# A change to a kernel

A Trainium2 kernel in raw Bass. Each change is traced through the code before it is run; then its result is given, and at the end why.

## The inputs

The reference program's inputs, by name, type and shape:

~~~text
L0_attn_x: float32 [16, 512, 256]
L0_attn_qkv_w: float32 [256, 768]
L0_attn_qkv_b: float32 [768]
L0_attn_rq_w: float32 [256, 64]
L0_attn_rq_b: float32 [64]
L0_attn_rkv_w: float32 [256, 128]
L0_attn_rkv_b: float32 [128]
L0_attn_rout_w: float32 [64, 256]
L0_attn_rout_b: float32 [256]
L0_attn_out_w: float32 [256, 256]
L0_attn_out_b: float32 [256]
L0_attn_gl_w: float32 [16, 1]
L0_attn_gr_w: float32 [16, 1]
L0_ffn_gate_w: float32 [8, 256]
L0_ffn_w_gate: float32 [8, 256, 352]
L0_ffn_w_up: float32 [8, 256, 352]
L0_ffn_w_down: float32 [8, 352, 256]
L0_ffn_sw_gate: float32 [256, 704]
L0_ffn_sw_up: float32 [256, 704]
L0_ffn_sw_down: float32 [704, 256]
~~~

## The kernel

This version passes the check below. Parts that the changes do not touch are left out, as marked.

~~~python
import concourse.bass as bass
from concourse import mybir
from contextlib import ExitStack
class Steps:
    def __init__(self, sem, per, before=0):
        self.sem, self.per, self.before, self.at, self.done = sem, per, before, 0, None
    def begin(self, seq):
        self.seq, self.at = seq, 0
    def next(self):
        self.at += 1
        return self.sem, self.before + self.seq * self.per + self.at
    def end(self):
        assert self.at == self.per, (self.at, self.per)
class Banks:
    def __init__(self, uses, full, free):
        self.where = {name: (b, k) for b, names in enumerate(uses) for k, name in enumerate(names)}
        self.per = [len(names) for names in uses]
        self.fulls, self.frees = full, free
    def bank(self, name):
        return self.where[name][0]
    def full(self, name):
        return self.fulls[self.bank(name)]
# ... lines 23 to 33 left out
    def filled(self, seq, name):
        b, k = self.where[name]
        return self.fulls[b], seq * self.per[b] + k + 1
def sandwich_kernel(nc, x, qkv_w, qkv_b, rq_w, rq_b, rkv_w, rkv_b, rout_w, rout_b, out_w, out_b, gl_w, gr_w,
                    gate_w, w_gate, w_up, w_down, sw_gate, sw_up, sw_down, out):
    f32, f32r, i32 = mybir.dt.float32, mybir.dt.float32r, mybir.dt.int32
    ALU, ACT, AX = mybir.AluOpType, mybir.ActivationFunctionType, mybir.AxisListType
    P = 128
    SEQS, S, D = x.shape
    T = S // P
    C = D // P
    HEADS, HD = 16, D // 16
    G, HG = 4, 4
    PAD = P // HG
# ... lines 48 to 53 stand in the diff
    LC = S // LAT
    DA = D + HEADS
    E, F = w_gate.shape[0], w_gate.shape[2]
    FS = sw_gate.shape[1]
    SCALE = HD ** -0.5
    AHEAD = 5
    EPS, NEG, TINY = 1e-5, -1e30, 1e-30
    RSQRT_SEED = 0x5F3759DF
    SETUP_STEPS, NORM_STEPS, LATENT_STEPS, TAIL_STEPS, RESIDUAL_STEPS = 12, 14, 5, 25, 28
    ROUTE_STEPS, END_STEPS, WEIGHT_STEPS, LAST_STEPS = 20, 26, 18, 19
    x1_dram = nc.dram_tensor("x1_scratch", (SEQS, S, D), f32, kind="Internal").ap()
    xn2_dram = nc.dram_tensor("xn2_scratch", (SEQS, S, D), f32, kind="Internal").ap()
    with ExitStack() as ctx:
        def sem(name):
            return ctx.enter_context(nc.semaphore(name))
        psum = [ctx.enter_context(nc.psum_tensor(f"bank{b}", [P, 512], f32)) for b in range(8)]
        ident = ctx.enter_context(nc.sbuf_tensor("ident", [P, P], f32))
        attention = ExitStack()
        with attention:
            def sb(name, shape, dt=f32):
                return attention.enter_context(nc.sbuf_tensor(name, shape, dt))
# ... lines 75 to 89 left out
            brv = sb("brv", [P, LAT])
            bout = sb("bout", [P, D])
            gl = sb("gl", [P, HD])
            gr = sb("gr", [P, HD])
            ones = sb("ones", [1, S])
            mask_window = sb("mask_window", [P, WIN])
            mask_first = sb("mask_first", [P, P])
            lat_add = sb("lat_add", [P, T, LAT])
            rk_mask = sb("rk_mask", [P, LH, LAT])
            rv_mask = sb("rv_mask", [P, 2, LAT])
            x_in = sb("x_in", [P, T, D])
            x_res = sb("x_res", [P, T, D])
            xn = sb("xn", [P, T, D])
            xT_h = sb("xT_h", [P, C, S], f32r)
# ... lines 104 to 110 stand in the diff
            maxT = sb("maxT", [HG, G, S], f32r)
            prob = sb("prob", [P, 4, 2, WIN])
            pvT = sb("pvT", [P, G, S])
            pool = sb("pool", [P, C, LAT])
            pool2 = sb("pool2", [P, C, 2, LAT])
            rqT = sb("rqT", [P, S])
            rk_t = sb("rk_t", [P, LAT])
            rkD = sb("rkD", [P, LH, LAT])
            rv_t = sb("rv_t", [P, LAT])
            rvD = sb("rvD", [P, 2, LAT])
            lat = sb("lat", [P, T, LH, LAT])
            lat_s = sb("lat_s", [P, 3, T, LH])
            latpT = sb("latpT", [P, 2, S])
            latT = sb("latT", [P, S])
            mixed = sb("mixed", [P, 2, D])
            gate_s = sb("gate_s", [P, 2, 6, HEADS])
            mixT_h = sb("mixT_h", [P, 2, C, P], f32r)
            mixT_l = sb("mixT_l", [P, 2, C, P], f32r)
            att = sb("att", [P, T, D])
            stats = sb("stats", [P, 3, T, 6])
            mv = sb("mv", [P, 3, T, 2])
            rstd = sb("rstd", [P, 3, 3, T])
            wqk_f = pvT[:, 0:2, :].rearrange("p g s -> p (g s)").rearrange("p (j c n) -> p j c n", j=2, c=C)
            x_res_flat = x_res[:, :, :].rearrange("p t d -> p (t d)")
            wv_f = x_res_flat[:, 0:C * DA].rearrange("p (c n) -> p c n", c=C)
# ... lines 136 to 141 stand in the diff
            spread = [sem(f"spread{x}") for x in range(HALVES)]
            max_placed = [sem(f"max_placed{g}") for g in range(G)]
            prob_ready, prob_used, pv_read = sem("prob_ready"), sem("prob_used"), sem("pv_read")
            pool_ready, rv_ready = sem("pool_ready"), sem("rv_ready")
            lat_max, lat_exp, lat_ready = sem("lat_max"), sem("lat_exp"), sem("lat_ready")
            exp_written = sem("exp_written")
            z_ready, sig_exp, mixTh_ready = sem("z_ready"), sem("sig_exp"), sem("mixTh_ready")
            x1_ready, xn2_ready, stored = sem("x1_ready"), sem("xn2_ready"), sem("stored")
            step_setup, step_front, step_mid, step_tail, step_residual = (
                sem("step_setup"), sem("step_front"), sem("step_mid"), sem("step_tail"), sem("step_residual"))
            order = (["xT0", "xT1", "k0", "q0", "k1", "q1", "v0", "v1", "v2", "v3",
                      "rq", "rk", "rv", "m0", "ls0", "ls1", "m1", "m2", "m3", "lT0", "lT1", "lo"])
            front = Banks([order[0::2], order[1::2]], [sem("front_full0"), sem("front_full1")],
# ... lines 155 to 158 left out
            scores = Banks([(smax + tail_s)[0::2], (smax + tail_s)[1::2]], [sem("score_full0"), sem("score_full1")],
# ... lines 160 to 163 left out
            keyed = Banks([(strans + tail_t)[0::2], (strans + tail_t)[1::2]], [sem("keyed_full0"), sem("keyed_full1")],
                          [sem("keyed_free0"), sem("keyed_free1")])
            KB = [psum[2], psum[3]]
# ... lines 167 to 169 left out
            loads = []
            for j in range(2):
                for c in range(C):
                    loads.append((wqk_f[:, j, c, :], qkv_w[c * P:(c + 1) * P, j * D:(j + 1) * D]))
                for half in range(HALVES):
                    first = j * D + half * P
                    loads.append((bqk[:, j, half:half + 1], qkv_b[first:first + P].rearrange("(h d a) -> d h a", d=HD, a=1)))
            for c in range(C):
                rows = slice(c * P, (c + 1) * P)
                loads.append((wv_f[:, c, 0:D], qkv_w[rows, 2 * D:3 * D]))
                loads.append((wout_f[:, c, :], out_w[rows, :]))
                loads.append((wrq_f[:, c, 0:LAT], rq_w[rows, :]))
                loads.append((wrk[:, c, 0:LAT], rkv_w[rows, 0:LAT]))
                loads.append((wrv[:, c, :], rkv_w[rows, LAT:2 * LAT]))
            loads.append((wrout[0:LAT, 0:D], rout_w))
            loads.append((wrout[LAT:LAT + 1, 0:D], rout_b.rearrange("(a n) -> a n", a=1)))
            loads.append((bv[:, 0:D], qkv_b[2 * D:3 * D].partition_broadcast(P)))
            loads.append((bout[:, :], out_b.partition_broadcast(P)))
            loads.append((gl[:, :], gl_w.rearrange("d a -> (d a)").partition_broadcast(P)))
            loads.append((gr[:, :], gr_w.rearrange("d a -> (d a)").partition_broadcast(P)))
            loads.append((brv[:, :], rkv_b[LAT:2 * LAT].partition_broadcast(P)))
# ... lines 191 to 204 stand in the diff
                        sp.wait_ge(xn_ready, i)
                        sp.dma_start(x_in[:, :, :], x[i].rearrange("(t p) d -> p t d", p=P)).then_inc(x_loaded, 16)
# ... lines 207 to 227 stand in the diff
                        sp.wait_ge(xn2_ready, i + 1)
                        sp.dma_start(xn2_dram[i].rearrange("(t p) d -> p t d", p=P), att[:, :, :]).then_inc(stored, 16)
                    def load_residual(i):
                        sp.wait_ge(stored, 32 * i)
                        sp.dma_start(x_res[:, :, :], x[i].rearrange("(t p) d -> p t d", p=P)).then_inc(xres_loaded, 16)
                    front_loads(0)
                    spread_keys(0)
                    load_residual(0)
                    front_loads(1)
                    place_max(0)
                    spread_keys(1)
                    with sp.Fori(0, SEQS - 2) as j:
                        front_loads(j + 2)
# ... lines 241 to 250 left out
                def _(pool_):
# ... lines 252 to 254 left out
                    e.memset(ones[:, :], 1.0).then_inc(zeroed, 1)
                    pool_.wait_ge(zeroed, 1)
                    parts = [latT[LAT:LAT + 1, :]]
                    for hp in range(2):
                        parts.append(rv_mask[0:LAT, hp, 32 * hp:32 * hp + HD])
                        parts.append(rv_mask[LAT:P, hp, 32 * hp + HD:32 * hp + 2 * HD])
# ... lines 261 to 263 left out
                    e.memset(v_sb[:, :, :, HD:HD + 1], 1.0)
# ... lines 265 to 274 left out
                    e.affine_select(out=mask_window[:, P:WIN], in_=mask_window[:, P:WIN], compare_op=ALU.is_gt, fill=NEG,
# ... lines 276 to 280 left out
                    e.affine_select(out=rk_mask[:, :, :], in_=rk_mask[:, :, :], compare_op=ALU.is_ge, fill=0.0,
                                    base=0, pattern=[[-HD, LH], [0, LAT]], channel_multiplier=1).then_inc(consts, 1)
                    pool_.wait_ge(consts, 2)
                    e.affine_select(out=rk_mask[:, :, :], in_=rk_mask[:, :, :], compare_op=ALU.is_ge, fill=0.0,
                                    base=HD - 1, pattern=[[HD, LH], [0, LAT]], channel_multiplier=-1).then_inc(consts, 1)
# ... lines 286 to 289 left out
                    def select(i):
                        n = 0
                        for g in range(G):
                            for b in range(T):
                                for hp in range(2):
                                    wait_alone(*keyed.read(i, f"T{g}{b}{hp}"))
# ... lines 296 to 298 left out
                                    if b < T - 1:
                                        after = prob[:, n % 4, :, P:WIN]
# ... lines 301 to 307 left out
                def _(act):
                    e = nc.scalar
                    def minus_max(i, g):
                        act.wait_ge(*front.filled(i, f"m{g}"))
                        act.wait_ge(max_placed[g], 16 * i)
                        e.activation(maxT[:, g, :], FB[front.bank(f"m{g}")][0:HG, :], ACT.Copy,
# ... lines 314 to 318 left out
                    def exps(i, g, b):
                        w = WIN if b < T - 1 else P
                        for hp in range(2):
                            n = (g * T + b) * 2 + hp
                            name = f"T{g}{b}{hp}"
                            act.wait_ge(*keyed.filled(i, name))
                            act.wait_ge(prob_used, 2 * G * T * i + max(n - 3, 0))
                            src = KB[keyed.bank(name)][:, :].rearrange("p (h q) -> p h q", h=2)
                            e.activation(prob[:, n % 4, :, 0:w], src[:, :, 0:w], ACT.Exp,
                                         scale=SCALE).then_inc(keyed.free(name), 1)
                    def keep_pv(i, g):
                        act.wait_ge(prob_used, 2 * T * (G * i + g + 1))
                        if g == 0:
                            act.wait_ge(*scores.all_filled(i, "pv3"))
                        e.activation(pvT[:, g, :], PV[g % 2][:, :], ACT.Copy).then_inc(pv_read, 1)
                    def mid(i, nxt):
# ... lines 335 to 338 left out
                        for g in range(G):
                            for b in range(T):
# ... lines 341 to 348 left out
                                if g == G - 1 and b == 0:
                                    for hp in range(2):
                                        act.wait_ge(*front.filled(i, f"lT{hp}"))
                                        e.activation(latpT[:, hp, :], FB[front.bank(f"lT{hp}")][:, :],
                                                     ACT.Copy).then_inc(front.free(f"lT{hp}"), 1)
                                if g == G - 1 and b == 2:
                                    act.wait_ge(*front.filled(i, "lo"))
                                    e.activation(latT[0:LAT, :], FB[front.bank("lo")][0:LAT, :],
                                                 ACT.Copy).then_inc(front.free("lo"), 1)
# ... lines 358 to 360 left out
                    def seam(prev, nxt):
                        for t in range(T + 1):
                            if nxt is not None and t < HALVES:
                                act.wait_ge(*front.filled(nxt, f"k{t}"))
                                act.wait_ge(spread[t], SPREAD * nxt)
                                e.activation(qk_h[:, 1, t, :], FB[front.bank(f"k{t}")][:, :], ACT.Identity,
                                             bias=bqk[:, 1, t:t + 1]).then_inc(kh_ready, 1)
                                act.wait_ge(*front.filled(nxt, f"q{t}"))
                                e.activation(qk_h[:, 0, t, :], FB[front.bank(f"q{t}")][:, :], ACT.Identity,
# ... lines 370 to 376 left out
                            if prev is not None and t >= 1:
                                u = t - 1
                                act.wait_ge(*scores.filled(prev, f"mix{u}"))
# ... lines 380 to 383 left out
                                e.activation(mixT_h[:, u % 2, :, :].rearrange("p c n -> p (c n)"),
                                             SB[scores.bank(f"mix{u}")][:, 0:D], ACT.Copy).then_inc(mixTh_ready, 1)
# ... lines 386 to 396 left out
                def _(dve):
# ... lines 398 to 402 left out
                        value = value if isinstance(value, int) else dve.to_reg(value)
                        dve.wait_ge(consts, 1)
                        dve.wait_ge(s, value)
                    def link(steps, op, alone=False):
                        s, value = steps.next()
                        op.then_inc(s, 1)
                        (wait_alone if alone else dve.wait_ge)(s, value)
                    def rsqrt(steps, k):
                        y, v, w = rstd[:, k, 0, :], rstd[:, k, 1, :], rstd[:, k, 2, :]
                        link(steps, e.tensor_scalar(v, mv[:, k, :, 1], EPS, None, ALU.add))
                        link(steps, e.tensor_scalar(w.bitcast(i32), v.bitcast(i32), 1, None, ALU.logical_shift_right))
                        link(steps, e.tensor_scalar(y.bitcast(i32), w.bitcast(i32), -1, RSQRT_SEED, ALU.mult, ALU.add))
                        for _ in range(3):
# ... lines 416 to 421 stand in the diff
                    for c in range(C):
                        link(setup, e.tensor_tensor(wtmp.rearrange("p (h d) -> p h d", d=HD),
                                                    wv_f[:, c, 0:D].rearrange("p (h d) -> p h d", d=HD),
                                                    gl[:, :].unsqueeze(1).to_broadcast([P, HEADS, HD]), ALU.mult))
                        link(setup, e.tensor_reduce(wv_f[:, c, D:DA], wtmp.rearrange("p (h d) -> p h d", d=HD), AX.X, ALU.add))
                    for tile, vec in ((bv, gl), (wrout, gr)):
                        link(setup, e.tensor_tensor(wtmp.rearrange("p (h d) -> p h d", d=HD),
                                                    tile[:, 0:D].rearrange("p (h d) -> p h d", d=HD),
                                                    vec[:, :].unsqueeze(1).to_broadcast([P, HEADS, HD]), ALU.mult))
                        link(setup, e.tensor_reduce(tile[:, D:DA], wtmp.rearrange("p (h d) -> p h d", d=HD), AX.X, ALU.add))
                    by_head = "p j c (x h d) -> p (j c x) d h"
                    by_dim = "p j c (x d h) -> p (j c x) d h"
                    qk_full = wqk_f.rearrange(by_head, x=HALVES, h=PER_HALF)
# ... lines 435 to 437 left out
                    for full, hi, lo in ((wv_f, wv_h, wv_l), (wrq_f, wrq_h, wrq_l), (wout_f, wout_h, wout_l)):
                        link(setup, e.tensor_copy(hi[:], full))
                        op = e.tensor_tensor(lo[:], full, hi[:].bitcast(f32), ALU.subtract)
# ... lines 441 to 463 left out
                        op.then_inc(xn_ready, 1)
                        norm1.end()
                    def maxima(i, g):
                        for b in range(T):
                            maxima_of(i, g, b)
                    def maxima_of(i, g, b):
                        for hp in range(2):
                            name = f"M{g}{b}{hp}"
                            wait_alone(*scores.filled(i, name))
                            for hh in range(2):
                                src = SB[scores.bank(name)][:, hh * WIN:(hh + 1) * WIN]
                                if b == 0:
                                    src, mask = src[:, P:WIN], mask_first[:, :]
# ... lines 477 to 483 stand in the diff
                        for n in range(2):
                            dve.wait_ge(*front.filled(i, f"ls{n}"))
                            op = e.tensor_tensor(lat[:, 2 * n:2 * n + 2, :, :],
                                                 FB[front.bank(f"ls{n}")][:, :].rearrange("p (t h l) -> p t h l", t=2, h=LH),
                                                 lat_add[:, 2 * n:2 * n + 2, :].unsqueeze(2).to_broadcast([P, 2, LH, LAT]), ALU.add)
                            op.then_inc(front.free(f"ls{n}"), 1)
                            dve.wait_ge(*front.read(i, f"ls{n}"))
                        flat = lat[:, :, :, :].rearrange("p t h l -> p (t h) l")
                        m = lat_s[:, 0, :, :].rearrange("p t h -> p (t h)")
                        link(latent, e.tensor_reduce(m, flat, AX.X, ALU.max))
                        link(latent, e.tensor_scalar(m, m, NEG / 2, None, ALU.max))
                        e.tensor_tensor(flat, flat, m.unsqueeze(2).to_broadcast([P, T * LH, LAT]), ALU.subtract).then_inc(lat_max, 1)
                    def latents_b(i):
# ... lines 497 to 502 left out
                        e.tensor_tensor(flat, flat, r.unsqueeze(2).to_broadcast([P, T * LH, LAT]), ALU.mult).then_inc(lat_ready, 1)
# ... lines 504 to 539 left out
                    def xT_low(i):
# ... lines 541 to 547 left out
                        op = e.tensor_scalar(pool2[:, :, :, :], pool[:, :, :].unsqueeze(2).to_broadcast([P, C, 2, LAT]),
                                             1.0 / LC, None, ALU.mult)
                        op.then_inc(pool_ready, 1)
                    def kq_low(i, half):
                        for name, ready, j in (("k", kh_ready, 1), ("q", qh_ready, 0)):
                            dve.wait_ge(ready, HALVES * i + half + 1)
                            e.scalar_tensor_tensor(qk_l[:, j, half, :], FB[front.bank(f"{name}{half}")][:, :], bqk[:, j, half:half + 1],
                                                   qk_h[:, j, half, :].bitcast(f32), ALU.add, ALU.subtract
                                                   ).then_inc(front.free(f"{name}{half}"), 1)
                    def values(i, t):
                        src = FB[front.bank(f"v{t}")]
                        dve.wait_ge(*front.filled(i, f"v{t}"))
                        e.tensor_tensor(v_sb[:, t, :, 0:HD], src[:, 0:D].rearrange("p (h d) -> p h d", d=HD),
                                        bv[:, 0:D].rearrange("p (h d) -> p h d", d=HD), ALU.add)
                        e.tensor_tensor(v_sb[:, t, :, HD + 1], src[:, D:DA], bv[:, D:DA], ALU.add).then_inc(front.free(f"v{t}"), 1)
                    def latent_keys(i):
# ... lines 564 to 566 left out
                        e.tensor_tensor(rkD[:, :, :], rk_mask[:, :, :], rk_t[:, :].unsqueeze(1).to_broadcast([P, LH, LAT]), ALU.mult)
# ... lines 568 to 570 left out
                        e.tensor_tensor(rvD[:, :, :], rv_mask[:, :, :], rv_t[:, :].unsqueeze(1).to_broadcast([P, 2, LAT]),
                                        ALU.mult).then_inc(rv_ready, 1)
                    def gate_in(i, t):
                        u = t % 2
                        a = SB[scores.bank(f"pv{t}")][:, :].rearrange("p (n w) -> p n w", w=PAD)
                        r = KB[keyed.bank(f"rem{t}")]
                        loc = mixed[:, u, :].rearrange("p (n d) -> p n d", d=HD)
                        dve.wait_ge(*scores.filled(i, f"pv{t}"))
                        link(gates, e.tensor_scalar(gate_s[:, u, 0, :], a[:, :, HD], TINY, None, ALU.max))
                        link(gates, e.reciprocal(gate_s[:, u, 1, :], gate_s[:, u, 0, :]))
                        link(gates, e.tensor_tensor(gate_s[:, u, 0, :], a[:, :, HD + 1], gate_s[:, u, 1, :], ALU.mult))
                        dve.wait_ge(*keyed.filled(i, f"rem{t}"))
                        e.tensor_tensor(gate_s[:, u, 2, :], r[:, D:DA], gate_s[:, u, 0, :], ALU.add).then_inc(z_ready, 1)
                        if t >= 2:
                            dve.wait_ge(*scores.filled(i, f"mix{t - 2}"))
                        e.tensor_tensor(loc, a[:, :, 0:HD], gate_s[:, u, 1, :].unsqueeze(2).to_broadcast([P, HEADS, HD]),
                                        ALU.mult).then_inc(scores.free(f"pv{t}"), 1)
                        dve.wait_ge(*scores.read(i, f"pv{t}"))
                        link(gates, e.tensor_tensor(mixed[:, u, :], mixed[:, u, :], r[:, 0:D], ALU.subtract))
                    def gate_out(i, t):
                        u = t % 2
                        loc = mixed[:, u, :].rearrange("p (n d) -> p n d", d=HD)
                        dve.wait_ge(sig_exp, T * i + t + 1)
                        link(gates, e.reciprocal(gate_s[:, u, 5, :], gate_s[:, u, 4, :]))
                        link(gates, e.tensor_tensor(loc, loc, gate_s[:, u, 5, :].unsqueeze(2).to_broadcast([P, HEADS, HD]), ALU.mult))
                        e.tensor_tensor(mixed[:, u, :], mixed[:, u, :], KB[keyed.bank(f"rem{t}")][:, 0:D],
                                        ALU.add).then_inc(keyed.free(f"rem{t}"), 1)
                    def mix_low(i, t):
                        dve.wait_ge(mixTh_ready, T * i + t + 1)
                        e.tensor_tensor(mixT_l[:, t % 2, :, :].rearrange("p c n -> p (c n)"), SB[scores.bank(f"mix{t}")][:, 0:D],
                                        mixT_h[:, t % 2, :, :].rearrange("p c n -> p (c n)").bitcast(f32),
                                        ALU.subtract).then_inc(scores.free(f"mix{t}"), 1)
# ... lines 603 to 676 left out
                    residual_stats(SEQS - 1)
                    residual_norm(SEQS - 1)
                @block.tensor
                def _(pe):
                    e = nc.tensor
                    def exact(out_, lh, ll, rh, rl, first, last):
                        e.matmul(out_, lh, rh, start=first, stop=False)
                        e.matmul(out_, lh, rl, start=False, stop=False)
                        return e.matmul(out_, ll, rh, start=False, stop=last)
                    def window(i, g, b):
                        lo, w = (P, P) if b == 0 else (0, WIN)
                        for hp in range(2):
                            name = f"M{g}{b}{hp}"
# ... lines 690 to 700 stand in the diff
                            window(i, g, b)
                    def spread_in(i, g):
                        if g % 2 == 0:
                            pe.wait_ge(spread[g // 2], SPREAD * (i + 1))
                    def turn_max(i, g):
                        name = f"m{g}"
                        for bank in range(2):
                            pe.wait_ge(*scores.read(i, f"M{g}{T - 1}{bank}"))
                        pe.wait_ge(*front.drained(i, name))
                        for b in range(T):
                            op = e.matmul(FB[front.bank(name)][0:HG, b * P:(b + 1) * P], row_max[:, g, b, :], ident[:, :],
                                          start=True, stop=True, is_transpose=True)
                        op.then_inc(front.full(name), 1)
                    def keyed_scores(i, g, b):
                        w = WIN if b < T - 1 else P
# ... lines 716 to 725 stand in the diff
                        w = WIN if b < T - 1 else P
                        pe.wait_ge(prob_ready, 2 * G * T * i + n + 1)
                        if b == 0 and hp == 0:
                            pe.wait_ge(pv_read, G * i + max(g - 1, 0))
# ... lines 730 to 736 stand in the diff
                        op.then_inc(prob_used, 1)
                    def turn_x(i):
                        pe.wait_ge(xn_ready, i + 1)
                        for c in range(C):
                            name = f"xT{c}"
                            pe.wait_ge(*front.drained(i, name))
                            for t in range(T):
                                op = e.matmul(FB[front.bank(name)][:, t * P:(t + 1) * P], xn[:, t, c * P:(c + 1) * P], ident[:, :],
                                              start=True, stop=True, is_transpose=True)
                            op.then_inc(front.full(name), 1)
                    def mid(i, nxt):
                        windows(i, 0)
                        pe.wait_ge(*front.drained(i, "rq"))
                        for c in range(C):
                            op = exact(FB[front.bank("rq")][:, :], wrq_h[:, c, :], wrq_l[:, c, :],
                                       xT_h[:, c, :], xT_l[:, c, :], c == 0, c == C - 1)
                        op.then_inc(front.full("rq"), 1)
# ... lines 754 to 758 left out
                        op.then_inc(front.full("rk"), 1)
# ... lines 760 to 763 left out
                        op.then_inc(front.full("rv"), 1)
# ... lines 765 to 770 left out
                        for n in range(2):
                            name = f"ls{n}"
                            pe.wait_ge(*front.drained(i, name))
                            for t in (2 * n, 2 * n + 1):
                                op = e.matmul(FB[front.bank(name)][:, (t % 2) * WIN:(t % 2 + 1) * WIN], rqT[:, t * P:(t + 1) * P],
                                              rkD[:, :, :].rearrange("p h l -> p (h l)"), start=True, stop=True)
                            op.then_inc(front.full(name), 1)
                        n = 0
                        for g in range(G):
                            pe.wait_ge(max_placed[g], 16 * (i + 1))
                            for b in range(T):
# ... lines 782 to 793 left out
                                if g == G - 1 and b == 0:
                                    pe.wait_ge(lat_ready, i + 1)
                                    for hp in range(2):
                                        name = f"lT{hp}"
                                        pe.wait_ge(*front.drained(i, name))
                                        for t in range(T):
                                            op = e.matmul(FB[front.bank(name)][:, t * P:(t + 1) * P],
                                                          lat[:, t, 2 * hp:2 * hp + 2, :].rearrange("p h l -> p (h l)"), ident[:, :],
                                                          start=True, stop=True, is_transpose=True)
                                        op.then_inc(front.full(name), 1)
                                if g == G - 1 and b == 2:
                                    pe.wait_ge(*front.drained(i, "lo"))
                                    for hp in range(2):
                                        pe.wait_ge(*front.read(i, f"lT{hp}"))
                                        op = e.matmul(FB[front.bank("lo")][0:LAT, :], rvD[:, hp, :], latpT[:, hp, :],
                                                      start=(hp == 0), stop=(hp == 1))
                                    op.then_inc(front.full("lo"), 1)
# ... lines 811 to 814 left out
                    def seam(prev, nxt):
                        for t in range(T + 2):
                            if prev is not None and t < T:
                                name = f"pv{t}"
                                pe.wait_ge(pv_read, G * (prev + 1))
                                pe.wait_ge(*scores.drained(prev, name))
                                for g in range(G):
                                    op = e.matmul(SB[scores.bank(name)][:, g * P:(g + 1) * P], pvT[:, g, t * P:(t + 1) * P],
                                                  ident[:, :], start=True, stop=True, is_transpose=True)
                                op.then_inc(scores.full(name), 1)
                                name = f"rem{t}"
                                pe.wait_ge(*front.read(prev, "lo"))
                                pe.wait_ge(*keyed.drained(prev, name))
                                e.matmul(KB[keyed.bank(name)][:, 0:DA], latT[:, t * P:(t + 1) * P], wrout[:, :],
                                         start=True, stop=True).then_inc(keyed.full(name), 1)
                            if nxt is not None and t < HALVES:
                                for j, kind in ((1, "k"), (0, "q")):
                                    name = f"{kind}{t}"
                                    if name == "k0":
# ... lines 834 to 836 left out
                                    w = slice(t * P, (t + 1) * P)
# ... lines 838 to 840 left out
                                    op.then_inc(front.full(name), 1)
                            if nxt is not None and HALVES <= t < HALVES + 2:
                                for n in (2 * (t - HALVES), 2 * (t - HALVES) + 1):
# ... lines 844 to 848 left out
                                    op.then_inc(front.full(name), 1)
                            if prev is not None and 1 <= t <= T:
                                u, name = t - 1, f"mix{t - 1}"
                                pe.wait_ge(*keyed.read(prev, f"rem{u}"))
                                pe.wait_ge(*scores.drained(prev, name))
                                for c in range(C):
                                    op = e.matmul(SB[scores.bank(name)][:, c * P:(c + 1) * P], mixed[:, u % 2, c * P:(c + 1) * P],
                                                  ident[:, :], start=True, stop=True, is_transpose=True)
                                op.then_inc(scores.full(name), 1)
                            if prev is not None and t >= 2:
                                u, name = t - 2, f"out{t - 2}"
                                pe.wait_ge(*scores.read(prev, f"mix{u}"))
# ... lines 861 to 864 left out
                                op.then_inc(outs.full(name), 1)
# ... lines 866 to 876 left out
        with ffn:
            def sb(name, shape, dt=f32):
                return ffn.enter_context(nc.sbuf_tensor(name, shape, dt))
            TILES = SEQS * T
            REGION = SEQS * S + P
# ... lines 882 to 889 left out
            ys_dram = nc.dram_tensor("ys_scratch", (SEQS, S, D), f32, kind="Internal").ap()
# ... lines 891 to 923 left out
            with shared:
                def sb(name, shape, dt=f32):
                    return shared.enter_context(nc.sbuf_tensor(name, shape, dt))
# ... lines 927 to 933 left out
                moving = sb("moving", [P, 4 * S + 4 * F])
                silu = moving[:, 0:2 * S].rearrange("p (u s) -> p u s", u=2)
                h_f = moving[:, 2 * S:4 * S].rearrange("p (u s) -> p u s", u=2)
                stage = moving[:, 4 * S:4 * S + 4 * F].rearrange("p (u f) -> p u f", u=2)
# ... lines 938 to 940 left out
                before = sb("before", [P, P])
# ... lines 942 to 948 left out
                rows = sb("rows", [P, 2, T, D])
                rT_h = sb("rT_h", [P, C, S], f32r)
                rT_l = sb("rT_l", [P, C, S], f32r)
                lgT = sb("lgT", [P, S])
                h_h = sb("h_h", [P, 2, S], f32r)
                h_l = sb("h_l", [P, 2, S], f32r)
# ... lines 955 to 966 left out
                for c in range(C):
                    for j, w in ((0, sw_gate), (1, sw_up)):
                        shared_pieces.append((w[c * P:(c + 1) * P, :], ws_f[:, c, j, :], ws_h[:, c, j, :], ws_l[:, c, j, :]))
                for n in range(FCS):
                    shared_pieces.append((sw_down[n * P:n * P + fs[n], :], wsd_f[0:fs[n], n, :],
# ... lines 972 to 974 left out
                with nc.Block() as block:
                    @block.sync
                    def _(sp):
# ... lines 978 to 982 left out
                        def load(j, u):
                            sp.wait_ge(scattered[u], 16 * 2 * T * j)
                            sp.dma_start(rows[:, u, :, :], xn2_dram[bass.ds(2 * j + u, 1)].rearrange("a (t p) d -> p (a t) d", p=P)
# ... lines 986 to 998 left out
                        for n, (src, full, _, _) in enumerate(shared_pieces):
                            sp.dma_start(full, src).then_inc(piece_in[n], 16)
# ... lines 1001 to 1015 left out
                    def _(gp):
# ... lines 1017 to 1030 left out
                        def scatter(i, u):
# ... lines 1032 to 1034 left out
                            for t in range(T):
                                for k in range(2):
                                    e.indirect_dma_start(out=xg_dram, out_offset=bass.IndirectOffsetOnAxis(ap=pos[:, u, t, k:k + 1], axis=0),
                                                         in_=rows[:, u, t, :], in_offset=None).then_inc(scattered[u], 16)
                        def split_chunk(j, u):
                            i = 2 * j + u
                            full = stage[:, u, :]
                            hi, lo = (w[:, bass.ds(i, 1), :, :].rearrange("p a k f -> p (a k f)") for w in (wgu_h, wgu_l))
                            gp.wait_ge(stage_in[u], 32 * (j + 1))
                            e.tensor_copy(hi, full).then_inc(chunk_high, 1)
                            gp.wait_ge(chunk_high, i + 1)
                            e.tensor_tensor(lo, full, hi.bitcast(f32), ALU.subtract).then_inc(stage_split, 1)
# ... lines 1047 to 1058 left out
                    def _(act):
# ... lines 1060 to 1096 left out
                        for n, (_, full, hi, _) in enumerate(shared_pieces):
                            act.wait_ge(piece_in[n], 16)
                            e.activation(hi, full, ACT.Copy).then_inc(shared_high, 1)
# ... lines 1100 to 1105 left out
                    def _(dve):
# ... lines 1107 to 1116 left out
                        def over_e(ap):
                            return ap.unsqueeze(2).to_broadcast([P, T, E])
                        def over_t(ap):
                            return ap.unsqueeze(1).to_broadcast([P, T, E])
# ... lines 1121 to 1195 left out
                        for n, (_, full, hi, lo) in enumerate(shared_pieces):
                            dve.wait_ge(shared_high, n + 1)
                            e.tensor_tensor(lo, full, hi.bitcast(f32), ALU.subtract).then_inc(shared_split, 1)
# ... lines 1199 to 1205 left out
                        NB = BLOCKS + 1
# ... lines 1207 to 1213 left out
                        src, dst = nb, ca
                        for d in (1, 2, 4):
                            link(ending, e.tensor_copy(dst[:, 0:d], src[:, 0:d]))
                            link(ending, e.tensor_tensor(dst[:, d:E], src[:, d:E], src[:, 0:E - d], ALU.add))
                            src, dst = dst, (cb if dst is ca else ca)
# ... lines 1219 to 1222 left out
                        def per_block(ap):
                            return ap[0:1, :].unsqueeze(1).to_broadcast([1, NB, E])
                        dve.wait_ge(stage_split, SEQS)
                        work, row = (moving[0:1, k * NB * E:(k + 1) * NB * E].rearrange("a (b x) -> a b x", x=E) for k in range(2))
                        blk = numbers[:, 0:NB].unsqueeze(2).to_broadcast([1, NB, E])
# ... lines 1228 to 1231 left out
                        link(ending, e.tensor_scalar(row, blk, float(P), None, ALU.mult))
                        link(ending, e.tensor_tensor(row, row, per_block(excl), ALU.add))
                        link(ending, e.tensor_tensor(work, ex, eb.unsqueeze(2).to_broadcast([1, NB, E]), ALU.is_equal))
                        link(ending, e.tensor_tensor(work, work, row, ALU.mult))
# ... lines 1236 to 1243 left out
                    def _(pe):
# ... lines 1245 to 1249 left out
                        def gate_up(i, n):
                            name, p = f"g{n}", fs[n]
                            w = slice(n * P, n * P + p)
# ... lines 1253 to 1258 left out
                            op.then_inc(gates2.full(name), 1)
                        def down(i, n):
# ... lines 1261 to 1265 left out
                            for t in range(T):
                                half = slice((t % 2) * D, (t % 2 + 1) * D)
                                op = exact(YB[t // 2][:, half], h_h[0:p, n % 2, t * P:(t + 1) * P], h_l[0:p, n % 2, t * P:(t + 1) * P],
# ... lines 1269 to 1273 left out
                        def turn_rows(i, j, u):
                            pe.wait_ge(row_loaded[u], 16 * (j + 1))
                            for c in range(C):
                                name = f"xT{c}"
                                pe.wait_ge(*small.drained(i, name))
                                for t in range(T):
                                    op = e.matmul(SM[small.bank(name)][:, t * P:(t + 1) * P], rows[:, u, t, c * P:(c + 1) * P], ident[:, :],
                                                  start=True, stop=True, is_transpose=True)
                                op.then_inc(small.full(name), 1)
                        def logits(i):
# ... lines 1284 to 1288 left out
                            op.then_inc(small.full("lgT"), 1)
                        def turn_logits(i):
# ... lines 1291 to 1295 left out
                            op.then_inc(small.full("lg"), 1)
                        def ranks(i):
# ... lines 1298 to 1301 left out
                            e.matmul(out_, all_ones[:, :], rt[:, 7, :, :].rearrange("p t x -> p (t x)"), start=False, stop=True
                                     ).then_inc(small.full("rk"), 1)
# ... lines 1304 to 1336 left out
            with experts:
                def sb(name, shape, dt=f32):
                    return experts.enter_context(nc.sbuf_tensor(name, shape, dt))
# ... lines 1340 to 1355 left out
                with nc.Block() as block:
                    @block.sync
                    def _(sp):
                        second_part_over(sp)
                        def load(b, n):
                            row = sp.value_load(table[0:1, 0, bass.ds(b, 1)], min_val=0, max_val=E * REGION)
                            sp.dma_start(bx[:, n, :], xg_dram[bass.ds(row, P), :]).then_inc(blk_loaded[n], 16)
# ... lines 1363 to 1459 left out
                    def _(pe):
# ... lines 1461 to 1489 left out
                        def down(b, u, x_):
                            pe.wait_ge(bt_low, b + 1)
                            pe.wait_ge(by_read, b)
                            for n in range(FCE):
                                wh, wl = (w[0:fe[n], n, bass.ds(x_, 1), :].rearrange("p a d -> p (a d)") for w in (wd_h, wd_l))
                                out_, hh, hl = psum[5][:, 0:D], bhT_h[0:fe[n], u, n, :], bhT_l[0:fe[n], u, n, :]
                                e.matmul(out_, hh, wh, start=(n == 0), stop=False)
                                e.matmul(out_, hh, wl, start=False, stop=False)
# ... lines 1498 to 1541 left out
            with last:
                def sb(name, shape, dt=f32):
                    return last.enter_context(nc.sbuf_tensor(name, shape, dt))
# ... lines 1545 to 1563 left out
                with nc.Block() as block:
                    @block.sync
                    def _(sp):
                        third_part_over(sp)
                        def load(j, u):
                            i = R * j + u
                            for src, dst in ((x1_dram, f_x1), (ys_dram, f_ys)):
                                sp.dma_start(dst[:, u, :, :], src[bass.ds(i, 1)].rearrange("a (t p) d -> p (a t) d", p=P)).then_inc(fin_loaded[u], 16)
# ... lines 1572 to 1611 left out
                    def _(dve):
# ... lines 1613 to 1628 left out
                        for k in range(2):
                            link(prepare, e.tensor_tensor(picked[:, :, :], oh_all[:, k, :, :],
                                                          shift[:, :].unsqueeze(1).to_broadcast([P, TILES, E]), ALU.mult))
# ... lines 1632 to 1697 left out
def kernel(**inputs):
# ... lines 1699 to 1704 left out
    for name in _INS:
        a = _np.ascontiguousarray(inputs[name])
        arrays[f"in_{name}_dram"] = a
        args.append(nc.dram_tensor(f"in_{name}_dram", a.shape, _mybir.dt.from_np(a.dtype), kind="ExternalInput").ap())
    for i, (shape, dtype) in enumerate(_OUTS):
        dt = _mybir.dt.from_np(_np.dtype(dtype))
        args.append(nc.dram_tensor(f"out_{i}_dram", shape, dt, kind="ExternalOutput").ap())
# ... lines 1712 to 1714 left out
~~~

## The check

Each version is built for the chip and then run in the instruction-level simulator with its race detector on. The run must end, and the outputs must be finite and agree with the reference within bounds. A version can fail by a data race, a semaphore race, a deadlock, NaN or inf, wrong values, a read of memory that it has not written, or a refusal by the build. The simulator fills memory that was never written with NaN and refuses most reads of bytes that still belong to an earlier tile. The race detector takes semaphore waits and drains, with what follows from them, as order. Queue order serves between TensorE's matmuls and transposes, except in the row-tile case below; on another engine it does not order a compute instruction's write after an earlier compute instruction's read, whatever the distance. It also counts as data races, when nothing orders them, two engines on one PSUM bank and 32-partition quadrant, reads included; two matmuls from different row tiles of one tiling mode into one bank and quadrant; and two Pool instructions in which different Q7 cores both read or both write the same 16 partitions, the cores being counted from each operand's start partition. A wait on an engine's compute instruction covers its earlier compute instructions. Most reads of SBUF or PSUM bytes last written under another tensor's name are refused, padding included.

## Change 1, to the kernel above

~~~diff
--- before.py
+++ after.py
@@ -48,6 +48,8 @@
     HALVES, PER_HALF = 2, HEADS // 2
     PAIR = P // 2
     TERMS = 3 * HD
+    MAX_ROW = PAIR + TERMS
+    ROWS = slice(0, MAX_ROW + 2)
     SPREAD = 16 * 2 * 3 * 2
     WIN = 2 * P
     LAT, LH = 64, 4
@@ -104,7 +106,7 @@
             xT_l = sb("xT_l", [P, C, S], f32r)
             qk_h = sb("qk_h", [P, 2, HALVES, S], f32r)
             qk_l = sb("qk_l", [P, 2, HALVES, S], f32r)
-            kS = sb("kS", [P, HEADS // 2, S], f32r)
+            kS = sb("kS", [P, HEADS, S], f32r)
             qS = sb("qS", [P, HEADS // 2, S], f32r)
             v_sb = sb("v_sb", [P, T, HEADS, PAD])
             row_max = sb("row_max", [P, G, T, HG])
@@ -136,6 +138,7 @@
             wrq_f = x_res_flat[:, C * DA:C * (DA + P)].rearrange("p (c n) -> p c n", c=C)
             wout_f = att[:, 0:C, :]
             wtmp = x_in[:, 0, :]
+            keys_zeroed = sem("keys_zeroed")
             zeroed, consts, weights_in, split = sem("zeroed"), sem("consts"), sem("weights_in"), sem("split")
             x_loaded, xres_loaded, xn_ready = sem("x_loaded"), sem("xres_loaded"), sem("xn_ready")
             xTh_ready, kh_ready, qh_ready = sem("xTh_ready"), sem("kh_ready"), sem("qh_ready")
@@ -191,14 +194,16 @@
             loads.append((brq[0:LAT, :], rq_b.rearrange("(n a) -> n a", a=1)))
             loads.append((brk[0:LAT, :], rkv_b[0:LAT].rearrange("(n a) -> n a", a=1)))
             for par in range(2):
-                row = par * PAIR + TERMS
-                loads.append((kS[row:row + 1, :, :].bitcast(f32), ones[:, :].unsqueeze(1).to_broadcast([1, HEADS // 2, S])))
+                row = MAX_ROW + par
+                loads.append((kS[row:row + 1, par:HEADS:2, :].bitcast(f32), ones[:, :].unsqueeze(1).to_broadcast([1, HEADS // 2, S])))
             with nc.Block() as block:
                 @block.sync
                 def _(sp):
                     sp.wait_ge(zeroed, 1)
                     with nc.allow_non_contiguous_dma(reason="512 biases, once"):
                         for n, (dst, src) in enumerate(loads):
+                            if n == len(loads) - 2:
+                                sp.wait_ge(keys_zeroed, 2)
                             sp.dma_start(dst, src).then_inc(weights_in, 16)
                     sp.wait_ge(split, 1)
                     def front_loads(i):
@@ -207,21 +212,22 @@
                     def spread_keys(i):
                         sp.wait_ge(prob_used, 2 * T * G * i)
                         for half in range(HALVES):
-                            tiles = slice(half * HEADS // 4, (half + 1) * HEADS // 4)
+                            tiles = [slice(half * HEADS // 4, (half + 1) * HEADS // 4),
+                                     [slice(half * HEADS // 2 + par, (half + 1) * HEADS // 2, 2) for par in range(2)]]
                             for j, name, dst, high, low in ((1, "k", kS, (0, 2), 1), (0, "q", qS, (0, 1), 2)):
                                 sp.wait_ge((qh_ready, kh_ready)[j], HALVES * i + half + 1)
                                 for term in high:
                                     for par in range(2):
                                         r = par * PAIR + term * HD
-                                        sp.dma_start(dst[r:r + HD, tiles, :].bitcast(f32), qk_h[par:P:2, j, half, :].bitcast(f32)).then_inc(spread[half], 16)
+                                        sp.dma_start(dst[r:r + HD, tiles[1][par] if j else tiles[0], :].bitcast(f32), qk_h[par:P:2, j, half, :].bitcast(f32)).then_inc(spread[half], 16)
                                 sp.wait_ge(*front.read(i, f"{name}{half}"))
                                 for par in range(2):
                                     r = par * PAIR + low * HD
-                                    sp.dma_start(dst[r:r + HD, tiles, :].bitcast(f32), qk_l[par:P:2, j, half, :].bitcast(f32)).then_inc(spread[half], 16)
+                                    sp.dma_start(dst[r:r + HD, tiles[1][par] if j else tiles[0], :].bitcast(f32), qk_l[par:P:2, j, half, :].bitcast(f32)).then_inc(spread[half], 16)
                     def place_max(i):
                         for g in range(G):
                             sp.wait_ge(*front.read(i, f"m{g}"))
-                            sp.dma_start(qS[TERMS:P:PAIR, 2 * g:2 * g + 2, :].bitcast(f32), maxT[:, g, :].bitcast(f32)).then_inc(max_placed[g], 16)
+                            sp.dma_start(qS[MAX_ROW:MAX_ROW + 2, 2 * g:2 * g + 2, :].bitcast(f32), maxT[:, g, :].bitcast(f32)).then_inc(max_placed[g], 16)
                     def stores(i):
                         sp.wait_ge(x1_ready, i + 1)
                         sp.dma_start(x1_dram[i].rearrange("(t p) d -> p t d", p=P), x_res[:, :, :]).then_inc(stored, 16)
@@ -416,6 +422,8 @@
                             link(steps, e.tensor_tensor(w, y, y, ALU.mult))
                             link(steps, e.scalar_tensor_tensor(w, w, -0.5, v, ALU.mult, ALU.mult))
                             link(steps, e.scalar_tensor_tensor(y, w, 1.5, y, ALU.add, ALU.mult))
+                    for tile in (kS, qS):
+                        e.memset(tile[:].bitcast(f32), 0.0).then_inc(keys_zeroed, 1)
                     setup.begin(0)
                     dve.wait_ge(weights_in, 16 * len(loads))
                     dve.wait_ge(consts, 3)
@@ -477,7 +485,7 @@
                                 else:
                                     mask = mask_window[:, :]
                                 op = e.tensor_tensor_reduce(out=src, in0=src, in1=mask, scale=1.0, scalar=3 * NEG,
-                                                            op0=ALU.add, op1=ALU.max, accum_out=row_max[:, g, b, 2 * hp + hh:2 * hp + hh + 1])
+                                                            op0=ALU.add, op1=ALU.max, accum_out=row_max[:, g, b, 2 * hh + hp:2 * hh + hp + 1])
                             op.then_inc(scores.free(name), 1)
                     def latents_a(i):
                         latent.begin(i)
@@ -690,11 +698,9 @@
                             pe.wait_ge(*scores.drained(i, name))
                             dst = SB[scores.bank(name)]
                             k0 = max(b - 1, 0) * P
-                            rows = slice(hp * PAIR, hp * PAIR + TERMS)
-                            for hh in range(2):
-                                op = e.matmul(dst[:, hh * WIN + lo:(hh + 1) * WIN], qS[rows, 2 * g + hh, b * P:(b + 1) * P],
-                                              kS[rows, 2 * g + hh, k0:k0 + w], start=True, stop=True)
-                            op.then_inc(scores.full(name), 1)
+                            rows, tile = slice(0, MAX_ROW), 2 * g + hp
+                            e.matmul(dst[:, :].rearrange("p (h q) -> p h q", h=2)[:, :, lo:WIN], qS[rows, tile, b * P:(b + 1) * P],
+                                     kS[rows, 2 * tile:2 * tile + 2, k0:k0 + w], start=True, stop=True).then_inc(scores.full(name), 1)
                     def windows(i, g):
                         spread_in(i, g)
                         for b in range(T):
@@ -716,10 +722,10 @@
                         for hp in range(2):
                             name = f"T{g}{b}{hp}"
                             pe.wait_ge(*keyed.drained(i, name))
-                            rows = slice(hp * PAIR, hp * PAIR + TERMS + 1)
+                            tile = 2 * g + hp
                             for hh in range(2):
-                                op = e.matmul(KB[keyed.bank(name)][:, hh * WIN:hh * WIN + w], kS[rows, 2 * g + hh, b * P:(b + 1) * P],
-                                              qS[rows, 2 * g + hh, b * P:b * P + w], start=True, stop=True)
+                                op = e.matmul(KB[keyed.bank(name)][:, hh * WIN:hh * WIN + w], kS[ROWS, 2 * tile + hh, b * P:(b + 1) * P],
+                                              qS[ROWS, tile, b * P:b * P + w], start=True, stop=True)
                             op.then_inc(keyed.full(name), 1)
                     def weigh_values(i, n):
                         g, b, hp = n // (2 * T), n // 2 % T, n % 2
@@ -730,7 +736,7 @@
                             if g < 2:
                                 pe.wait_ge(*outs.drained(i, f"out{g}"))
                         for hh in range(2):
-                            h = 2 * hh + hp
+                            h = 2 * hp + hh
                             op = e.matmul(PV[g % 2][h * PAD:(h + 1) * PAD, b * P:b * P + w], v_sb[:, b, g * HG + h, :],
                                           prob[:, n % 4, hh, 0:w], start=(b == 0), stop=(b == T - 1),
                                           skip_group_check=True)
~~~

### Trace

1. The diff, in order.
 - Constants: `MAX_ROW = PAIR + TERMS` and `ROWS = slice(0, MAX_ROW + 2)` are new.
 - `kS` grows from 8 to 16 slots; a semaphore `keys_zeroed` appears.
 - The last two loads move their ones to rows `MAX_ROW + par`, slots `par:HEADS:2`; sync gets a wait before them.
 - `spread_keys` sends k to one slot per head. `place_max` targets `qS[MAX_ROW:MAX_ROW + 2]`.
 - DVE memsets `kS` and `qS`. The `row_max` column becomes `2 * hh + hp`.
 - `window` becomes one matmul; `keyed_scores` uses `ROWS`; `weigh_values` uses `h = 2 * hp + hh`.

2. Sizes. `wqk_f` views `pvT[:, 0:2, :]` as j=2, c=C, n. With 512-wide banks filled by `T` blocks of 128, S=512 and T=4, so 1024 = 2·C·D gives D=256, C=2. Then HD=16, TERMS=48, PAIR=64, MAX_ROW=112, ROWS=0:114, PAD=32. Both row ranges fit in 128 partitions.

3. Space. `kS` grows by 8·512·4 = 16384 bytes per partition. The printed attention tensors come to about 151 KiB with the new `kS`. The weights declared in the omitted lines have views of 1 to 4 KiB each in high and low copies, roughly 25 KiB. The Trainium skill gives about 208 KiB usable on trn2, so the margin is tens of KiB, although the exact total cannot be formed.

4. Does the key spread put each head in its own slot? Partition p of `qk_h` is d·8 + head-in-half, from `"p j c (x d h) -> p (j c x) d h"`. `qk_h[par:P:2]` walks d=0..15 with four heads of that parity. For half 0, par 1 the slots are `slice(1, 8, 2)` = 1,3,5,7; for half 1, par 0 they are 8,10,12,14; for half 1, par 1 they are 9,11,13,15. Shape is [16,4,512] against [64,512], equal counts in the same order. Slot = head. q keeps tile = head//2 with rows par·64. Increments per half: 2 names × 3 terms × 2 parities × 16 = 192 = `SPREAD`.

5. Which rows enter the contraction, and who writes them? Windows read 0:112. For head 5 (tile 2, par 1), `kS` slot 5 holds data in rows 64:112; rows 0:48 are never spread, and rows 48:64 are not spread in either tensor. All those bytes come from the memsets `e.memset(tile[:].bitcast(f32), 0.0)`, under the names `kS` and `qS`. Even-head q in rows 0:48 meets zeros. The product is exact and finite. The bitcast memset on DVE is an SBUF write from partition 0, a legal operand, 4-byte elements.

6. Are the memsets ordered before the DMAs into the same bytes? Each memset increments `keys_zeroed`, total 2. Sync runs `if n == len(loads) - 2: sp.wait_ge(keys_zeroed, 2)` before the first ones load. Every spread and `place_max` is issued later by the same sequencer, so they start after that wait. A DMA begins after its issue, so both writes follow the memsets. PE waits `spread[g // 2] >= 192*(i+1)`, and those DMAs were issued after the `keys_zeroed` wait; the zeros are therefore ordered before PE reads them.

7. Can that wait deadlock? The memsets stand before `setup.begin(0)` and before `dve.wait_ge(weights_in, 16 * len(loads))`. The printed DVE lines above them are definitions. DVE needs nothing from the loads to do the memsets, so sync gets its 2, then issues the last two loads, and DVE gets its full count. The length of `loads` is unchanged. The wait is met by one value only, the total of both increments, so no ambiguity arises.

8. Ones rows. par 0: row 112, slots 0,2..14; par 1: row 113, slots 1,3..15. Destination [1,8,512] matches the broadcast. Spread rows end at 112, so these DMAs share no bytes. Other slots in each row stay zero. `ones` is guarded by `sp.wait_ge(zeroed, 1)`. PE's ordering after these loads runs through DVE's `weights_in` wait, the setup chain and the later norm and x readiness.

9. Does the maximum reach the right head? In `window`, tile = 2g+hp and bank half hh is slot 2·tile+hh, so hh is parity. DVE writes column 2·hh+hp. `turn_max` transposes that into maxT row 2·par+tile-in-group. `place_max` fills partition 112 with two tiles, then 113: rows 0,1 → par 0, rows 2,3 → par 1. For g=1, head 6 (hp=1, hh=0): column 1 → maxT row 1 → partition 112, tile 3. The k slot 6 has its one at row 112. Matches. Head 7: column 3 → partition 113, tile 3; matches slot 7.

10. The fused window matmul. b=0: lo=128, w=128, output [128,2,128], moving `kS[0:112, 2t:2t+2, 0:128]`, 256 columns. DVE reads only `P:WIN` then. b=1: k0=0, output [128,2,256], 512 columns, exactly one 2 KiB bank; b=3: k0=256, ends at 512. The PSUM rule of at most 512 columns in the Trainium skill is met. One start clears the bank and nothing else is open there. `scores.full` still rises once per name.

11. `keyed_scores`: stationary `kS[0:114, 2*tile+hh, ...]`, 128 columns, moving w=256 or 128 from `qS[0:114, tile]`; b=3 gives 384:512, in bounds. Two starts in one bank hit disjoint columns, with no accumulation after. Both use the same full-height rows, so there are no differing row tiles in one bank.

12. Does `place_max` for one group race a window that PE is still running? Windows stop at row 111 and the DMA writes 112:114, disjoint partitions. Keyed reads of 112:114 wait for `max_placed[g] >= 16*(i+1)`. The next sequence's `spread_keys` waits `prob_used >= 32*i`; `weigh_values` of the last n follows all keyed matmuls on PE, and the one completion covers earlier ones. `place_max` follows it on sync.

13. `weigh_values`: exps keep half hh of the bank in `prob[..., hh, :]`. Head in group is 2·hp+hh; g=3, hp=1, hh=0 gives h=2, v head 14, keyed slot 2·7+0=14. Output partitions 64:96, one quadrant per head, so each start at b=0 clears only its own quadrant. For h=2 at b=1, columns 128:256 accumulate and 256:384 overwrite, as the cleared bits require. Each head is still visited once per b.

14. Weighing. No fault turned up. The riskiest new access is PE reading the never-spread rows of `kS`, closed by the memsets together with `sp.wait_ge(keys_zeroed, 2)` before all spreads. The remaining doubt lies in the omitted declarations and builder checks. The forecast is a pass.

Verdict before the run: it passes the check (chance of passing: 88 in 100).

### Result

The version passed the check. It also gave the right result on a Trainium2 chip.

## Why change 1 passed

A near version read memory that it had not written, or went out of bounds:

~~~text
RuntimeError: Attempt to read data for sbuf tensor qS (id: 40) accessed memory that's partially uninitialized
~~~

From that version to this one:

~~~diff
--- before.py
+++ after.py
@@ -204,5 +204,5 @@
                         for n, (dst, src) in enumerate(loads):
                             if n == len(loads) - 2:
-                                sp.wait_ge(keys_zeroed, 1)
+                                sp.wait_ge(keys_zeroed, 2)
                             sp.dma_start(dst, src).then_inc(weights_in, 16)
                     sp.wait_ge(split, 1)
@@ -423,5 +423,6 @@
                             link(steps, e.scalar_tensor_tensor(w, w, -0.5, v, ALU.mult, ALU.mult))
                             link(steps, e.scalar_tensor_tensor(y, w, 1.5, y, ALU.add, ALU.mult))
-                    e.memset(kS[:].bitcast(f32), 0.0).then_inc(keys_zeroed, 1)
+                    for tile in (kS, qS):
+                        e.memset(tile[:].bitcast(f32), 0.0).then_inc(keys_zeroed, 1)
                     setup.begin(0)
                     dve.wait_ge(weights_in, 16 * len(loads))
~~~

The fused window matmul contracts `rows = slice(0, MAX_ROW)`, partitions 0 to 111, in one go. `spread_keys` fills only 0 to 47 and 64 to 111 of `qS`, and in each `kS` slot only one of these ranges. Partitions 48 to 63 of both tensors, and the other parity's range in each `kS` slot, have no writer except the new `e.memset(tile[:].bitcast(f32), 0.0)`. The two zero fills keep odd and even heads apart and make every read byte written. `sp.wait_ge(keys_zeroed, 2)` puts both fills before the ones rows, the spreads and `place_max`.

The near version zeroed only `kS` and waited for 1. Its message names `qS` as "partially uninitialized". The message does not name the reader; it is likely the first window matmul, whose stationary operand `qS[rows, tile, ...]` includes partitions 48 to 63. The zeros in `kS` there do not help, because the simulator refuses the read itself and NaN times zero would not be zero. The deciding rule, that unwritten bytes may as a rule not be read, comes from the check and the message. What the near version does on a chip is not run.

The trace in hindsight. Step 5 decided it: it lists the partitions no spread writes, says they lie in both tensors, and names the memset as their only writer. Steps 6 and 7 close the order and the possible deadlock of the wait. The near run confirms the `qS` half of step 5. Step 3 estimated the left-out weights at "roughly 25 KiB", and step 7 rested partly on DVE lines left out before the memsets; the clean build and run settle both doubts. The passing result also bears out the head mapping of steps 4 and 13; with step 9 recounted here, head 6 uses slot 6, column 1, partition 112 and tile 3.

To carry over. When separate matmuls over partition ranges are merged into one taller contraction, list for both operands the partitions that no copy writes, and check that each is zeroed under its own name before the copies and the first read.
